# A change to a kernel

A Trainium2 kernel in raw Bass. Each change is traced through the code before it is run; then its result is given, and at the end why.

## The inputs

From the reference program:

~~~python
kernel_name = 'mk_prb_d1_jaxref_r4_4902b3'
_drawn_inputs = setup_inputs
def setup_inputs(seed: int=0):
    np.random.seed(seed)
    _w = jnp.asarray
    def _L0_attn_setup():
        import jax, jax.numpy as jnp
        import numpy as np
        DIM = 256
        H = 16
        HD = DIM // H // 2
        LAMBDA_INIT = 0.8 - 0.6 * float(np.exp(-0.3 * 0))
        EPS = 1e-05
        def _rms_norm(x, w, eps):
            return x * jax.lax.rsqrt(jnp.mean(jnp.square(x), axis=-1, keepdims=True) + eps) * w
        key = jax.random.key(seed)
        ks = jax.random.split(key, 9)
        B, N = (4, 1024)
        return {'x': jax.random.normal(ks[0], (B, N, DIM), jnp.float32), 'w_qkv': jax.random.normal(ks[1], (3 * DIM, DIM), jnp.float32) * 0.02, 'w_proj': jax.random.normal(ks[2], (DIM, DIM), jnp.float32) * 0.02, 'b_proj': jnp.zeros((DIM,), jnp.float32), 'lambda_q1': jax.random.normal(ks[3], (HD,), jnp.float32) * 0.1, 'lambda_k1': jax.random.normal(ks[4], (HD,), jnp.float32) * 0.1, 'lambda_q2': jax.random.normal(ks[5], (HD,), jnp.float32) * 0.1, 'lambda_k2': jax.random.normal(ks[6], (HD,), jnp.float32) * 0.1, 'sub_norm_w': jnp.ones((2 * HD,), jnp.float32)}
    _L0_attn_in = _L0_attn_setup()
    def _L0_ffn_setup():
        import jax, jax.numpy as jnp
        import numpy as np
        B, S, D, E, F = (4, 512, 256, 8, 1024)
        key = jax.random.key(seed)
        k0, k1, k2, k3 = jax.random.split(key, 4)
        x = jax.random.normal(k0, (B, S, D), dtype=jnp.float32)
        wg = jax.random.normal(k1, (D, E), dtype=jnp.float32) * 0.02
        w_gate = jax.random.normal(k2, (E, D, F), dtype=jnp.float32) * 0.02
        w_down = jax.random.normal(k3, (E, F, D), dtype=jnp.float32) * 0.02
        return {'x': x, 'wg': wg, 'w_gate': w_gate, 'w_down': w_down}
    _L0_ffn_in = _L0_ffn_setup()
    _d = {'L0_attn_x': _L0_attn_in['x'], 'L0_attn_w_qkv': _L0_attn_in['w_qkv'], 'L0_attn_w_proj': _L0_attn_in['w_proj'], 'L0_attn_b_proj': _L0_attn_in['b_proj'], 'L0_attn_lambda_q1': _L0_attn_in['lambda_q1'], 'L0_attn_lambda_k1': _L0_attn_in['lambda_k1'], 'L0_attn_lambda_q2': _L0_attn_in['lambda_q2'], 'L0_attn_lambda_k2': _L0_attn_in['lambda_k2'], 'L0_attn_sub_norm_w': _L0_attn_in['sub_norm_w'], 'L0_ffn_wg': _L0_ffn_in['wg'], 'L0_ffn_w_gate': _L0_ffn_in['w_gate'], 'L0_ffn_w_down': _L0_ffn_in['w_down']}
    _x0 = _d['L0_attn_x']
    _d['L0_attn_x'] = jax.random.normal(jax.random.fold_in(jax.random.key(seed), 1), (4, 1024, 256), dtype=_x0.dtype)
    del _x0
    return _d
def setup_inputs(seed=0):
    import zlib
    import numpy as np
    out = dict(_drawn_inputs(seed))
    spreads = {'L0_attn_b_proj': (0.0, 0.1), 'L0_attn_sub_norm_w': (1.0, 0.2)}
    factors = {'L0_attn_lambda_q1': 64.0,
     'L0_attn_lambda_k1': 64.0,
     'L0_attn_lambda_q2': 8.0,
     'L0_attn_lambda_k2': 8.0}
    for name, (base, spread) in spreads.items():
        noise = np.random.default_rng([zlib.crc32(name.encode()), seed]).standard_normal(out[name].shape)
        drawn = base * np.exp(spread * noise) if base else spread * noise
        out[name] = jnp.asarray(drawn.astype(out[name].dtype))
    for name, factor in factors.items():
        out[name] = (out[name] * factor).astype(out[name].dtype)
    return out
~~~

## The kernel

This version passes the check below. Parts that the changes do not touch are left out, as marked.

~~~python
from contextlib import ExitStack
import numpy as np
import concourse.bass as bass
from concourse import mybir
P = 128
F32 = mybir.dt.float32
F32R = mybir.dt.float32r
BF16 = mybir.dt.bfloat16
I32 = mybir.dt.int32
ALU = mybir.AluOpType
ACT = mybir.ActivationFunctionType
AX = mybir.AxisListType
B, N, D = 4, 1024, 256
H, HD = 16, 8
VW = 2 * HD
T = B * N
NT = T // P
TB = N // P
KC = D // P
E, F = 8, 1024
C = 2 * T // E
FC = F // P
G = B * H
NTERM = 6
STACK = NTERM * HD
NEG = 2
# ... lines 27 to 36 left out
KEYS = 64
# ... lines 38 to 42 left out
QUAD = 32
LAMBDA_INIT = 0.8 - 0.6 * float(np.exp(-0.3 * 0))
EPS = 1e-5
SCALE = float(HD) ** -0.5
ROOT_BITS = float(0x5F3759DF)
F32_MAX = float(np.finfo(np.float32).max)
# ... lines 49 to 51 left out
CH = 512
# ... lines 53 to 57 left out
TILES = E * C // P
GROUP = 8
BETWEEN = 18
# ... lines 61 to 66 left out
FIRST_CODE = 134 * 2 ** 7
# ... lines 68 to 70 left out
HALF = 64
SROWS = STACK + NEG
FULL = HALF + SROWS
PIECES = ((0, 25), (25, SROWS), (HALF, HALF + 25), (HALF + 25, FULL))
X_PIECES = 16
def build_program(nc, x, w_qkv_t, w_proj_t, b_proj, lambdas, norm_w, wg, w_gate, w_down, out):
    ctx = ExitStack()
    with ctx:
        def sb(name, shape, dt):
            return ctx.enter_context(nc.sbuf_tensor(name, shape, dt))
        def sem(name):
            return ctx.enter_context(nc.semaphore(name))
        q_stack = nc.dram_tensor("q_stack", (NPART, G, 2, HD, N), BF16, kind="Internal").ap()
        k_stack = nc.dram_tensor("k_stack", (NPART, G, 2, HD, N), BF16, kind="Internal").ap()
# ... lines 85 to 91 stand in the diff
        def at(name, columns, first):
            return nc.alloc_sbuf_tensor_at(name, [P, columns], F32, offset=slab_at + 4 * first)
        def rounded_at(name, columns, first):
            return nc.alloc_sbuf_tensor_at(name, [P, columns], F32R, offset=slab_at + 4 * first)
# ... lines 96 to 111 left out
        v_stage = [slab[:, first:first + V_STAGE].rearrange("p (h t w) -> p h t w", h=H, t=TB)
                   for slab, first in ((arena_v, 2 * W_PART), (arena_v, 2 * W_PART + V_STAGE), (arena_r, 4 * CH))]
        w_ring = [arena[:, 0:4 * W_PART].rearrange("p (w i n) -> p w i n", w=2, i=2) for arena in (arena_v, arena_x)]
        w_parts = [rounded_at(f"w_parts{s}", 4 * W_PART, first)[:, :].rearrange("p (w i n) -> p w i n", w=2, i=2)
                   for s, first in ((0, SLAB_X + SLAB_T), (1, 0))]
# ... lines 117 to 122 left out
        w_qk = sb("w_qk", [P, KC, 2 * D], F32)
        max_qk = [qk_ring[:, k] for k in range(MAX_SLOTS)]
        score_qk = [later_slots[:, k] for k in range(SCORE_SLOTS)]
        w_v_router = sb("w_v_router", [P, KC, D + E], F32)
        w_proj = sb("w_proj", [P, KC, D], F32)
        b_sb = sb("b_sb", [P, D], F32)
# ... lines 129 to 134 left out
        half_factor = sb("half_factor", [P, 2], F32)
        ident = sb("ident", [P, P], F32)
        ident_bf = sb("ident_bf", [P, P], BF16)
# ... lines 138 to 143 stand in the diff
        rstd = sb("rstd", [P, NT], F32)
        logits = sb("logits", [P, NT, E], F32)
        lg_work = sb("lg_work", [P, NT, E], F32)
        lg_rest = sb("lg_rest", [P, NT, E], F32)
        expert_m8 = sb("expert_m8", [P, E], F32)
        token_code = sb("token_code", [P, 2, NT], BF16)
        top = sb("top", [P, 2, NT], F32)
        choice_m8 = sb("choice_m8", [P, 2, NT], F32)
        mask = sb("mask", [P, 2, NT, E], F32)
        mask_bf = sb("mask_bf", [P, 2, NT, E], BF16)
        earlier = sb("earlier", [P, 2, NT + 1, E], BF16)
# ... lines 155 to 158 left out
        loc = sb("loc", [P, 2, NT], F32)
        keep = sb("keep", [P, 2, NT], F32)
        slot = sb("slot", [P, 2, NT], F32)
# ... lines 162 to 168 stand in the diff
        numbers = arena_x[:, 0:2 * W_PART].bitcast(BF16).rearrange("p (n k) -> p n k", n=P)
        low_side = arena_x[:, 2 * W_PART:4 * W_PART].bitcast(BF16).rearrange("p (n k) -> p n k", n=P)
        tile_side = arena_r[:, 4 * CH:8 * CH].bitcast(BF16).rearrange("p (n k) -> p n k", n=TILES)
# ... lines 172 to 174 left out
        rows_out = slabs_r[:, 2, :].rearrange("p (s t d) -> p s t d", s=2, t=4)
# ... lines 176 to 185 left out
        gathered = sb("gathered", [P, 2, 2, D], F32)
# ... lines 187 to 194 left out
        proj_parts = rounded_at("proj_parts", 2 * KC * D, SLAB_X + SLAB_T + SLAB_V + 8 * CH)[:, :].rearrange(
            "p (i k n) -> p i k n", i=2, k=KC)
        banks = ctx.enter_context(nc.psum_tensor("banks", [P, 8, CH], F32))
# ... lines 198 to 200 left out
        OT_BANK = 5
        FIRST_ROWS_BANK, ROWS_BANK = 6, 2
        DOWN_BANK = 6
# ... lines 204 to 209 stand in the diff
        small_in = sem("small_in")
        consts = sem("consts")
        w_proj_ready = sem("w_proj_ready")
        dve_step = sem("dve_step")
# ... lines 214 to 224 left out
        xn_out = sem("xn_out")
        code_step = sem("code_step")
        numbers_ready = sem("numbers_ready")
# ... lines 228 to 233 stand in the diff
        middle_ready = sem("middle_ready")
        parts_ready = sem("parts_ready")
        parts_out = [sem(f"parts_out{i}") for i in range(PARTS)]
# ... lines 237 to 253 left out
        down_psum = sem("down_psum")
        down_copied = sem("down_copied")
        rows_stored = [sem(f"rows_stored{i}") for i in range(2)]
# ... lines 257 to 280 left out
        x_again = [sem(f"x_again{i}") for i in range(B)]
        gather_in = [sem(f"gather_in{i}") for i in range(2)]
        acc_ready = sem("acc_ready")
# ... lines 284 to 298 left out
        ROOT_HEADS = ((0, H), (H, 2 * H), (2 * H, 3 * H), (3 * H, G - 4), (G - 4, G))
# ... lines 300 to 359 left out
        def _(sp):
            w_columns = w_qkv_t.rearrange("(k p) n -> p k n", p=P)
            sp.dma_start(w_v_router[:, :, D:D + E], wg.rearrange("(k p) e -> p k e", p=P)).then_inc(w_v_in, 16)
            for i in range(NT // LN_CHUNK):
# ... lines 364 to 367 left out
                if i == 0:
                    sp.dma_start(w_v_router[:, :, 0:D], w_columns[:, :, 2 * D:3 * D]).then_inc(w_v_in, 16)
            sp.dma_start(w_qk[:], w_columns[:, :, 0:2 * D]).then_inc(w_qk_in, 16)
# ... lines 371 to 374 left out
            def load_gate(e, s):
                sp.dma_start(w_ring[s][:, 0, LO].rearrange("p (k f) -> p k f", k=KC), w_gate[bass.ds(e, 1)].rearrange("e (k p) f -> p (e k) f", p=P)).then_inc(gate_in[s], 16)
# ... lines 377 to 384 left out
            for b in range(B - 1):
                store_rows(b)
            store_v(0)
            store_rows(B - 1)
            load_gate(0, 0)
            for b in range(1, B):
                store_v(b)
            def load_run(g, s, plane, run):
# ... lines 393 to 395 left out
                if plane == 0:
                    rows = q_stack[part:part + 1, g, s].broadcast_to([terms, HD, N])
                else:
                    rows = k_stack[0:terms, g, s]
                sp.dma_start(to, rows).then_inc(max_in[g % MAX_SLOTS], 16)
# ... lines 401 to 413 left out
            def load_score_piece(g, piece):
                k = g % SCORE_SLOTS
                first, last = PIECES[piece]
# ... lines 417 to 420 left out
                sp.dma_start(score_qk[k][first:last], full_stack[g, first:last]).then_inc(score_in[k], 16)
# ... lines 422 to 424 left out
            def neg_rows_in(g):
                k = g % MAX_SLOTS
                sp.wait_ge(neg_turned, g + 1)
                if g < EARLY_HEADS:
                    for s in range(2):
                        rows = max_qk[k][HALF * s + STACK:HALF * s + SROWS, 0, :].rearrange("r (t b i) -> r t b i", b=P // QUAD, i=QUAD)
                        for b in range(P // QUAD):
                            first = QUAD * b + NEG * TB * s
                            sp.dma_start(rows[:, :, b, :], neg_blocks[first:first + NEG * TB, g % 2, :]).then_inc(neg_in[k], 16)
                else:
                    for b in range(P // QUAD):
                        first = HALF * (1 - b // 2) + STACK
                        rows = max_qk[k][first:first + NEG, 0, :].rearrange("r (u b i) -> r u b i", b=2, i=QUAD)
                        sp.dma_start(rows[:, :, b % 2, :], neg_blocks[QUAD * b:QUAD * (b + 1), g % 2, :]).then_inc(neg_in[k], 16)
            def store_piece(g, piece):
                k = g % MAX_SLOTS
                first, last = PIECES[piece]
                if piece == 0:
                    sp.wait_ge(neg_in[k], neg_landed(g))
                sp.dma_start(full_stack[g, first:last], max_qk[k][first:last]).then_inc(full_out[k], 16)
            def load_down(e, s):
                sp.dma_start(w_ring[s][:, 1, LO].rearrange("p (f d) -> p f d", f=FC), w_down[bass.ds(e, 1)].rearrange("e (k p) d -> p (e k) d", p=P)).then_inc(down_in[s], 16)
            def chunk(rows, n):
                return rows[bass.ds(n * CH, CH), :].rearrange("(t p) d -> p t d", p=P)
            for b in range(B):
                for m in range(4):
# ... lines 451 to 454 left out
                    sp.dma_start(stack[:, g0:g0 + H // 2].rearrange("j g s d n -> (g s d) j n"), parts[:, n % PARTS]).then_inc(parts_out[n % PARTS], 16)
                    if n == 2:
                        sp.wait_ge(v_out[0], 32)
# ... lines 458 to 463 stand in the diff
                            sp.wait_ge(parts_out[s], stored_by(s, s))
                    if HEAD_AT <= n < HEAD_AT + 4:
                        load_plane(0, (n - HEAD_AT) // 2, (n - HEAD_AT) % 2)
            for s in range(PARTS):
                sp.wait_ge(parts_out[s], stored_by(4 * B - 1, s))
# ... lines 469 to 471 left out
            def expert_step(n):
# ... lines 473 to 482 left out
                if n < SLOTS:
                    for half in range(2):
                        load_v_half(n, half)
# ... lines 486 to 493 stand in the diff
                    load_down(e + 2, e % 2)
                for h in range(late_heads.start):
                    if join_chunk(h) == n:
                        for piece in range(len(PIECES)):
                            store_piece(h, piece)
            for n in range(2 * E):
                expert_step(n)
            X_TILES = NT // X_PIECES
            def load_x(j):
                tiles = slice(X_TILES * j, X_TILES * (j + 1))
                sp.dma_start(acc[:, tiles, :], x_tiles[:, tiles, :]).then_inc(x_again[j * B // X_PIECES], 16)
            def max_runs(g, h, phase, phases):
                runs = [(s, plane, run) for s in range(2) for plane in range(2) for run in range(len(RUNS))]
                share = len(runs) // len(phases)
                at = phases.index(phase)
                if at == 0:
# ... lines 510 to 515 stand in the diff
                    if neg_turn_step(h) // STEPS + 1 == g and phase == 0:
                        neg_rows_in(h)
                    if store_step(h) == g:
                        if h < G - 4 and 1 <= phase <= 4:
                            store_piece(h, phase - 1)
                        if h >= G - 4 and phase == 1:
                            for piece in range(len(PIECES)):
                                store_piece(h, piece)
                for h in range(SCORE_SLOTS, G):
                    if score_load_step(h) == g:
                        if h < G - 4 and phase >= 4:
                            load_score_piece(h, phase - 4)
                        if h >= G - 4 and phase in (4, 5):
                            for piece in range(2 * (phase - 4), 2 * (phase - 3)):
                                load_score_piece(h, piece)
                if 1 <= g <= G - SLOTS:
                    if phase == 2:
                        sp.wait_ge(pv_done, KG * g)
                        load_v_half(g - 1 + SLOTS, 0)
                    if phase == 3:
                        load_v_half(g - 1 + SLOTS, 1)
                for h in range(late_heads.start):
                    if g == 0 and join_chunk(h) + 1 >= 2 * E and phase < 4:
                        max_runs(g, h + MAX_SLOTS, phase, (0, 1, 2, 3))
# ... lines 540 to 545 stand in the diff
            def attention_step(g):
                for phase in range(PHASES):
                    attention_phase(g, phase)
# ... lines 549 to 551 left out
                sp.wait_ge(y_ready, t + OUT_TILES)
                sp.dma_start(out_tiles[:, t:t + OUT_TILES, :], acc[:, t:t + OUT_TILES, :]).then_inc(stored, 16)
            sp.wait_ge(stored, 16 * NT // OUT_TILES)
# ... lines 555 to 560 stand in the diff
                                    base=0, pattern=[[-1, P]], channel_multiplier=1).then_inc(consts, 1)
            nc.gpsimd.affine_select(out=ident_bf[:], in_=zeros, compare_op=ALU.not_equal, fill=1.0,
                                    base=0, pattern=[[-1, P]], channel_multiplier=1).then_inc(consts, 1)
            nc.gpsimd.affine_select(out=before[:], in_=zeros, compare_op=ALU.is_ge, fill=1.0,
                                    base=0, pattern=[[-1, P]], channel_multiplier=1).then_inc(consts, 1)
            nc.gpsimd.iota(expert_m8[:], pattern=[[1, E]], base=-E, channel_multiplier=0,
                           allow_small_or_imprecise_dtypes=True).then_inc(consts, 1)
# ... lines 568 to 570 left out
            nc.gpsimd.iota(token_code[:, :, 0:1], pattern=[[0, 2], [0, 1]], base=P, channel_multiplier=1,
                           allow_small_or_imprecise_dtypes=True).then_inc(code_step, 1)
            for k in range(5):
# ... lines 574 to 579 stand in the diff
                s = n % 2
                if n >= 2:
                    pool.wait_ge(rows_t_psum, n - 1)
                for t in range(4):
                    nc.gpsimd.indirect_dma_start(
                        out=rows_in[:, s, t, :], out_offset=None, in_=token_rows,
                        in_offset=bass.IndirectOffsetOnAxis(ap=token_i[:, 4 * n + t:4 * n + t + 1], axis=0)).then_inc(rows_in_s[s], 16)
            pool.wait_ge(xn_out, 16 * B)
            pool.wait_ge(xt_psum, KC * NT // 4)
            for i in range(4):
                nc.gpsimd.iota(numbers[:, i * P // 4:(i + 1) * P // 4, :], pattern=[[1, P // 4], [0, 2 * NT]], base=i * P // 4,
                               channel_multiplier=0, allow_small_or_imprecise_dtypes=True).then_inc(numbers_ready, 1)
            pool.wait_ge(map_ready, 1)
            for n in range(2):
                find_rows(n)
            for s in range(PARTS):
                pool.wait_ge(parts_out[s], stored_by(4 * B - 1, s))
            pool.wait_ge(qk_psum, 4 * B)
            def scale_heads(g):
                pool.wait_ge(inv_ready, g + 1)
                nc.gpsimd.tensor_tensor(inv_sum[:], inv_sum[:], half_factor[:].unsqueeze(2).broadcast_to([P, 2, TB]),
                                        ALU.mult).then_inc(lam_applied, 1)
                pool.wait_ge(lam_applied, g + 1)
                nc.gpsimd.tensor_tensor(o_scaled[:], o_turned_sb[:, :, :, 0:VW],
                                        inv_sum[:].unsqueeze(3).broadcast_to([P, 2, TB, VW]), ALU.mult).then_inc(scaled_ready, 1)
                pool.wait_ge(scaled_ready, g + 1)
                nc.gpsimd.tensor_tensor(o_head[:], o_scaled[:, 0], o_scaled[:, 1], ALU.add).then_inc(o_summed, 1)
# ... lines 607 to 609 left out
            def square_sums(g):
# ... lines 611 to 614 left out
                nc.gpsimd.tensor_tensor(o_square[:], head, head, ALU.mult).then_inc(sq_step, 1)
                w, n = VW // 2, 1
                while w > 1:
                    pool.wait_ge(sq_step, 4 * g + n)
                    nc.gpsimd.tensor_tensor(o_square[:, :, 0:w], o_square[:, :, 0:w], o_square[:, :, w:2 * w],
                                            ALU.add).then_inc(sq_step, 1)
                    w, n = w // 2, n + 1
                pool.wait_ge(sq_step, 4 * g + n)
                nc.gpsimd.tensor_tensor(sq_sum[:, TB * g:TB * (g + 1)], o_square[:, :, 0], o_square[:, :, 1],
                                        ALU.add).then_inc(sq_ready, 1)
            def add_bias(t):
# ... lines 626 to 642 stand in the diff
                for c in range(2):
                    pool.wait_ge(pool_step, 2 * u + 1 + c)
                    if c == 0:
                        pool.wait_ge(xb_ready, u + 1)
                    else:
                        pool.wait_ge(acc_ready, 2 * u + 1)
                    nc.gpsimd.tensor_tensor(acc[:, u, :], acc[:, u, :], gathered[:, u % 2, c, :],
                                            ALU.add).then_inc(acc_ready, 1)
            def refine_root(k):
                z, y, step = square[:, root_columns(k)], inv_rms[:, root_columns(k)], newton[:, root_columns(k)]
                pool.wait_ge(estimated, k + 1)
                for i in range(3):
                    a, b = (-0.5, 1.5) if i < 2 else (-0.5 * VW ** 0.5, 1.5 * VW ** 0.5)
                    done = ROOT_STEPS * k + 4 * i
                    nc.gpsimd.tensor_tensor(step, z, y, ALU.mult).then_inc(root_step, 1)
                    pool.wait_ge(root_step, done + 1)
                    nc.gpsimd.tensor_tensor(step, step, y, ALU.mult).then_inc(root_step, 1)
                    pool.wait_ge(root_step, done + 2)
                    nc.gpsimd.tensor_scalar(step, step, a, b, ALU.mult, ALU.add).then_inc(root_step, 1)
                    pool.wait_ge(root_step, done + 3)
                    nc.gpsimd.tensor_tensor(y, y, step, ALU.mult).then_inc(root_step, 1)
                    pool.wait_ge(root_step, done + 4)
                nc.gpsimd.tensor_tensor(y, y, in_range[:, root_columns(k)], ALU.mult).then_inc(root_step, 1)
            def normalize_heads(k):
                first, last = ROOT_HEADS[k]
                heads = att[:, :, first:last, :]
                factors = inv_rms[:, root_columns(k)].rearrange("p (h t) -> p t h", h=last - first)
                pool.wait_ge(root_step, ROOT_STEPS * (k + 1))
                nc.gpsimd.tensor_tensor(heads, heads, factors.unsqueeze(3).broadcast_to([P, TB, last - first, VW]),
                                        ALU.mult).then_inc(normed, 1)
            def split_projection():
# ... lines 674 to 676 left out
                nc.gpsimd.tensor_tensor(proj_parts[:, LO], w_proj[:], proj_parts[:, HI].bitcast(F32), ALU.subtract).then_inc(proj_split, 1)
            def neg_split(g):
# ... lines 679 to 683 left out
                pool.wait_ge(neg_joined, g + 1)
                if g >= 2:
                    pool.wait_ge(neg_turned, g - 1)
# ... lines 687 to 692 stand in the diff
                                        ALU.subtract).then_inc(hidden_ready, 1)
            def next_weights_low(n):
                s, which = 1 - n // 2 % 2, n % 2
                pool.wait_ge(w_high, n + 1)
                nc.gpsimd.tensor_tensor(w_parts[s][:, which, LO], w_ring[s][:, which, LO], w_parts[s][:, which, HI].bitcast(F32),
                                        ALU.subtract).then_inc(w_low, 1)
            for n in range(2 * E):
# ... lines 700 to 702 left out
                    if join_chunk(h) == n:
                        neg_split(h)
                for f in range(2, FC):
# ... lines 706 to 713 stand in the diff
                        neg_split(h)
                if g + 1 in ROOT_AT:
                    refine_root(ROOT_AT.index(g + 1))
                    normalize_heads(ROOT_AT.index(g + 1))
                scale_heads(g)
                square_sums(g)
                t, c = divmod(g, 2)
                if c == 0:
# ... lines 722 to 728 stand in the diff
            normalize_heads(len(ROOT_AT))
            combine(NT - 1)
        @block.scalar
        def _(act):
# ... lines 733 to 736 left out
            def copy_v(n):
# ... lines 738 to 741 left out
                nc.scalar.copy(v_stage[b % 3][:, :, t, 0:VW], banks[:, 4 + n % 4, 0:D].rearrange("p (h w) -> p h w", h=H))
                nc.scalar.copy(logits[:, n, :], banks[:, 4 + n % 4, D:D + E]).then_inc(v_copied, 1)
            act.wait_ge(consts, 9)
            deviation(0)
            for quad in range(NT // 4 + 1):
                if quad % (LN_CHUNK // 4) == 0 and 4 * quad + LN_CHUNK < NT:
                    deviation(4 * quad // LN_CHUNK + 1)
                if quad < NT // 4:
                    for n in range(KC * quad, KC * (quad + 1)):
                        act.wait_ge(xt_psum, n + 1)
                        nc.scalar.copy(xn_t[:, n % KC, quad * CH:(quad + 1) * CH], banks[:, n % 4, :]).then_inc(xt_ready, 1)
# ... lines 753 to 756 left out
            def rows_t_high(n):
                act.wait_ge(rows_t_psum, n + 1)
                for c in range(KC):
                    nc.scalar.copy(rows_parts[:, HI, c, :], banks[:, rows_bank(n) + c, :]).then_inc(rows_high, 1)
            def part1(n):
# ... lines 762 to 765 left out
                nc.scalar.activation(parts[:, s, 0, :], banks[:, qk_bank(n):qk_bank(n) + 2, :].rearrange("p a n -> p (a n)"),
# ... lines 767 to 775 left out
            for n in range(4 * B):
# ... lines 777 to 779 left out
                if n + 1 < 4 * B:
# ... lines 781 to 798 left out
            for n in range(2 * E):
                for f in range(FC):
                    act.wait_ge(gate_psum, FC * n + f + 1)
                    nc.scalar.activation(hidden[:, LO, f, :], banks[:, f % 2, :], ACT.Gelu).then_inc(gelu_done, 1)
                    act.wait_ge(gelu_done, FC * n + f + 3)
                    nc.scalar.copy(hidden_parts[:, HI, f, :], hidden[:, LO, f, :]).then_inc(hidden_high, 1)
                    if n == 0 and f == 1:
                        middle(4 * B - 1)
                if n // 2 + 1 < E:
                    next_weights_high(n)
                if n + 1 < 2 * E:
# ... lines 810 to 812 left out
            def attention_step(g):
                for i in range(STEPS):
# ... lines 815 to 818 left out
                    nc.scalar.activation(probs[:, kg % PSLOTS, qh, :], banks[:, st_bank(STEPS * g + i), :],
# ... lines 820 to 828 left out
        def _(dve):
            chain = [0]
            def link(ins):
                chain[0] += 1
                ins.then_inc(dve_step, 1)
                dve.wait_ge(dve_step, chain[0])
            def mean_variance(i):
# ... lines 836 to 839 left out
                link(last)
                for t in tiles:
                    last = nc.vector.bn_aggr(mean_var[:, t, :], stats[:, t, :])
                link(last)
                var = mean_var[:, LN_CHUNK * i:LN_CHUNK * (i + 1), 1]
                nc.vector.tensor_scalar(var, var, EPS, None, ALU.add).then_inc(var_ready, 1)
            def normalize(i):
                tiles = slice(LN_CHUNK * i, LN_CHUNK * (i + 1))
                dve.wait_ge(std_ready, i + 1)
                link(nc.vector.reciprocal(rstd[:, tiles], std[:, tiles]))
                for t in range(LN_CHUNK * i, LN_CHUNK * (i + 1)):
                    nc.vector.tensor_scalar(xn[:, t, :], xn[:, t, :], mean_var[:, t, 0:1], rstd[:, t:t + 1],
                                            ALU.subtract, ALU.mult).then_inc(xn_ready, 1)
# ... lines 853 to 858 left out
            link(nc.vector.tensor_tensor(lam_prod[:], lam_in[:, 0::2, :], lam_in[:, 1::2, :], ALU.mult))
            nc.vector.tensor_reduce(lam_sum[:], lam_prod[:], AX.X, ALU.add).then_inc(lam_ready, 1)
            for k in range(KC):
                nc.vector.tensor_scalar(w_proj[:, k, :], w_proj[:, k, :], norm_sb[:, 0:1], 1.0 - LAMBDA_INIT,
                                        ALU.mult, ALU.mult).then_inc(w_proj_ready, 1)
            dve.wait_ge(consts, 10)
            def over_experts(ap, tiles):
                return ap.unsqueeze(2).broadcast_to([P, tiles, E])
            m8 = expert_m8[:].unsqueeze(1).broadcast_to([P, GROUP, E])
            def choose(c, lg, tiles):
                work = lg_work[:, tiles, :]
                link(nc.vector.tensor_reduce(top[:, c, tiles], lg, AX.X, ALU.max))
                link(nc.vector.tensor_tensor(work, lg, over_experts(top[:, c, tiles], GROUP), ALU.is_equal))
                link(nc.vector.tensor_tensor(work, work, m8, ALU.mult))
                link(nc.vector.tensor_reduce(choice_m8[:, c, tiles], work, AX.X, ALU.min))
                link(nc.vector.tensor_tensor(mask[:, c, tiles, :], m8, over_experts(choice_m8[:, c, tiles], GROUP), ALU.is_equal))
            for i in range(NT // GROUP):
# ... lines 876 to 878 left out
                link(nc.vector.scalar_tensor_tensor(out=lg_rest[:, tiles, :], in0=mask[:, 0, tiles, :], scalar=-3.0e38,
                                                    in1=logits[:, tiles, :], op0=ALU.mult, op1=ALU.add))
                choose(1, lg_rest[:, tiles, :], tiles)
                link(nc.vector.tensor_copy(mask_bf[:, :, tiles, :], mask[:, :, tiles, :]))
                for t in range(GROUP * i, GROUP * (i + 1)):
                    last = nc.vector.tensor_tensor(earlier[:, :, t + 1, :], earlier[:, :, t, :], mask_bf[:, :, t, :], ALU.add)
                    if t + 1 < NT:
                        link(last)
            last.then_inc(mask_ready, 1)
            link(nc.vector.tensor_tensor(lg_rest[:], logits[:], over_experts(top[:, 0, :], NT), ALU.subtract))
            nc.vector.tensor_tensor(gate_exp[:], top[:, 1, :], top[:, 0, :], ALU.subtract).then_inc(exp_in, 1)
            def split_rest(n):
                s = n % 2
                dve.wait_ge(part1_ready, n + 1)
                nc.vector.scalar_tensor_tensor(out=rest[:, s, :], in0=banks[:, qk_bank(n):qk_bank(n) + 2, :].rearrange("p a n -> p (a n)"),
                                               scalar=SCALE if n % 4 < 2 else 1.0, in1=parts[:, n % PARTS, 0, :],
                                               op0=ALU.mult, op1=ALU.subtract).then_inc(rest_ready, 1)
            def split_low(n):
                dve.wait_ge(middle_ready, n + 1)
                nc.vector.tensor_tensor(parts[:, n % PARTS, 2, :], rest[:, n % 2, :], parts[:, n % PARTS, 1, :],
                                        ALU.subtract).then_inc(parts_ready, 1)
            def find_slots():
                dve.wait_ge(count_psum, 1)
                link(nc.vector.tensor_tensor(where, banks[:, WHERE_BANK, :].rearrange("p (c t e) -> p c t e", c=2, t=NT), mask[:], ALU.mult))
                link(nc.vector.tensor_reduce(loc[:], where, AX.X, ALU.add))
                link(nc.vector.tensor_scalar(keep[:], loc[:], float(C), None, ALU.is_lt))
# ... lines 905 to 911 stand in the diff
                nc.vector.scalar_tensor_tensor(out=low_bf[:], in0=slot_tile[:], scalar=-float(P), in1=slot[:],
                                               op0=ALU.mult, op1=ALU.add)
                link(nc.vector.scalar_tensor_tensor(out=tile_bf[:], in0=slot_tile[:], scalar=1.0, in1=keep[:],
                                                    op0=ALU.add, op1=ALU.mult))
            def over(ap, rows):
                return ap[:].rearrange("p c t -> p (c t)").unsqueeze(1).broadcast_to([P, rows, 2 * NT])
            HALF_S, QUARTER = TILES // 2, P // 4
            def tile_is(h):
                rows = slice(h * HALF_S, (h + 1) * HALF_S)
                nc.vector.tensor_tensor(tile_side[:, rows, :], numbers[:, rows.start + 1:rows.stop + 1, :], over(tile_bf, HALF_S),
# ... lines 922 to 928 stand in the diff
            def low_is(q):
                rows = slice(q * QUARTER, (q + 1) * QUARTER)
                nc.vector.tensor_tensor(low_side[:, rows, :], numbers[:, rows, :], over(low_bf, QUARTER),
                                        ALU.is_equal).then_inc(sides_ready, 1)
            def find_tokens():
# ... lines 934 to 940 stand in the diff
                    nc.vector.tensor_tensor(rows_parts[:, LO, c, :], banks[:, rows_bank(n) + c, :], rows_parts[:, HI, c, :].bitcast(F32),
                                            ALU.subtract).then_inc(rows_t_ready, 1)
            def first_weights_low(which):
                dve.wait_ge(first_high, which + 1)
                nc.vector.tensor_tensor(w_parts[0][:, which, LO], w_ring[0][:, which, LO], w_parts[0][:, which, HI].bitcast(F32),
                                        ALU.subtract).then_inc(first_low, 1)
            for n in range(4 * B):
# ... lines 948 to 964 left out
                if n + 1 < 4 * B:
# ... lines 966 to 970 left out
            def choice_gates():
                dve.wait_ge(exp_out, 3)
                link(nc.vector.tensor_reduce(gate_sum[:], lg_rest[:], AX.X, ALU.add))
                link(nc.vector.reciprocal(gates[:, 0, :], gate_sum[:]))
                link(nc.vector.tensor_tensor(gates[:, 1, :], gate_exp[:], gates[:, 0, :], ALU.mult))
                link(nc.vector.tensor_tensor(gate_sum[:], gates[:, 0, :], gates[:, 1, :], ALU.add))
                link(nc.vector.tensor_scalar(gate_sum[:], gate_sum[:], 1e-9, None, ALU.max))
                link(nc.vector.reciprocal(gate_exp[:], gate_sum[:]))
                for c in range(2):
                    link(nc.vector.tensor_tensor(gates[:, c, :], gates[:, c, :], gate_exp[:], ALU.mult))
                link(nc.vector.tensor_tensor(lam_diff[:], lam_exp[:, 1:2], lam_exp[:, 0:1], ALU.subtract))
                nc.vector.memset(half_factor[:, 0:1], O_DOWN)
                link(nc.vector.tensor_scalar(half_factor[:, 1:2], lam_diff[:], -LAMBDA_INIT, O_DOWN, ALU.add, ALU.mult))
                link(nc.vector.tensor_tensor(gates[:], gates[:], keep[:], ALU.mult))
            def smax(m):
# ... lines 986 to 990 left out
                nc.vector.tensor_reduce(halves[:, :, j // 2], banks[:, smax_bank(m):smax_bank(m) + 2, :],
                                        AX.X, ALU.max, negate=True).then_inc(smax_done, 1)
            def half_max(n):
# ... lines 994 to 997 left out
                nc.vector.tensor_reduce(row_half[:, g % 2, h, u:u + 1], banks[:, half_bank(n), :],
# ... lines 999 to 1013 left out
            def down_sum(n, t):
                bank = DOWN_BANK + t % 2
                dve.wait_ge(down_psum, 4 * n + t + 1)
                nc.vector.tensor_reduce(rows_out[:, n % 2, t, :], banks[:, bank, :].rearrange("p (i d) -> p d i", i=2), AX.X,
                                        ALU.add).then_inc(down_copied, 1)
            def expert_step(n):
                e, s = n // 2, n % 2
                first = BETWEEN * n
# ... lines 1022 to 1024 left out
                for j in range(3):
                    smax(first + j)
                if n == 0:
                    split_low(4 * B - 1)
                for j in range(3, 6):
                    smax(first + j)
                for h in range(late_heads.start):
                    if join_chunk(h) == n:
                        neg_turn(h)
                for j in range(6, 12):
                    smax(first + j)
# ... lines 1036 to 1042 stand in the diff
                down_sum(n, 1)
                down_sum(n, 2)
                for j in range(15, 18):
                    smax(first + j)
                down_sum(n, 3)
                if n == 0:
                    choice_gates()
            for n in range(2 * E):
                expert_step(n)
            dve.wait_ge(down_copied, 8 * E)
            nc.vector.memset(o_columns(), 0.0).then_inc(o_cleared, 1)
            def o_turn(g):
                dve.wait_ge(pv_done, KG * (g + 1))
# ... lines 1056 to 1060 left out
            def estimate_root(k):
# ... lines 1062 to 1064 left out
                link(nc.vector.tensor_scalar(square[:, columns], sq_sum[:, columns], EPS * VW * O_DOWN ** 2, None, ALU.add))
                nc.vector.tensor_scalar(inv_rms[:, columns].bitcast(I32), square[:, columns].bitcast(I32), -0.5, ROOT_BITS,
                                        ALU.mult, ALU.add).then_inc(estimated, 1)
            def add_projected(t):
                dve.wait_ge(acc_ready, 2 * t + 2)
                dve.wait_ge(y_psum, t + 1)
                nc.vector.tensor_tensor(acc[:, t, :], banks[:, Y_BANKS[t % 3], 0:D], acc[:, t, :], ALU.add).then_inc(y_ready, 1)
# ... lines 1072 to 1090 left out
            def tile_low(t):
                dve.wait_ge(ot_copied, t + 1)
                nc.vector.tensor_tensor(o_parts[:, t % OT_SLOTS, LO], ot_bank(t), o_parts[:, t % OT_SLOTS, HI].bitcast(F32),
                                        ALU.subtract).then_inc(ot_ready, 1)
# ... lines 1095 to 1106 left out
        def _(pe):
            pe.wait_ge(consts, 4)
            def v_and_logits(quad):
                for n in range(4 * quad, 4 * quad + 4):
                    if n >= 4:
                        pe.wait_ge(v_copied, n - 3)
                    for c in range(KC):
                        mm = pe.matmul(banks[:, 4 + n % 4, 0:D + E], xn_t[:, c, n * P:(n + 1) * P], w_v_router[:, c, :],
                                       start=(c == 0), stop=(c == KC - 1))
                    mm.then_inc(v_psum, 1)
            for quad in range(NT // 4 + 1):
                if quad < NT // 4:
                    pe.wait_ge(xn_ready, 4 * quad + 4)
                    for n in range(KC * quad, KC * (quad + 1)):
                        if n >= 4:
                            pe.wait_ge(xt_ready, n - 3)
                        for i in range(4):
                            mm = pe.transpose(banks[:, n % 4, i * P:(i + 1) * P],
# ... lines 1125 to 1131 left out
            def count_earlier():
                pe.wait_ge(mask_ready, 1)
                counts = banks[:, WHERE_BANK, :]
                pe.matmul(counts, before[:], mask_bf[:].rearrange("p c t e -> p (c t e)"), start=True, stop=False)
                pe.matmul(counts, ones_bf[:, 0:P], earlier[:, :, 0:NT, :], start=False, stop=False)
                pe.matmul(counts[:, NT * E:2 * NT * E], ones_bf[:, 0:P], earlier[:, 0, NT, :].unsqueeze(1).broadcast_to([P, NT, E]),
# ... lines 1138 to 1195 left out
            def smax_matmuls(m):
                g, j = divmod(m, 2 * TB)
                qt, h = j // 2, j % 2
                for s in range(2):
                    rows = slice(HALF * s, HALF * s + STACK)
# ... lines 1201 to 1203 left out
            def half_scores(n):
# ... lines 1205 to 1209 left out
                for c in range(2):
                    for s in range(2):
                        rows = slice(HALF * s, HALF * s + STACK)
# ... lines 1213 to 1217 left out
            def scores_t(g, kg, qh):
                i = 2 * kg + qh
                pe.wait_ge(exp_done, STEPS * g + i + 1)
                for c in range(2):
                    for s in range(2):
                        rows = slice(HALF * s, HALF * s + SROWS)
# ... lines 1224 to 1228 left out
            def pv(g, kg):
# ... lines 1230 to 1233 left out
                for c in range(4):
                    columns = slice(c % 2 * CH // 2, (c % 2 + 1) * CH // 2)
                    for s in range(2):
                        rows = slice(KEYS * s, KEYS * (s + 1))
# ... lines 1238 to 1241 left out
            def down_tile(n, f, t):
# ... lines 1243 to 1246 left out
                if t >= 2 and f == 0:
                    pe.wait_ge(down_copied, 4 * n + t - 1)
# ... lines 1249 to 1253 left out
                if f == FC - 1:
                    mm.then_inc(down_psum, 1)
            def expert_step(n):
                e = n // 2
                if n % 2 == 0:
                    if e == 0:
                        pe.wait_ge(rest_ready, 4 * B - 1)
# ... lines 1261 to 1266 left out
                for f in range(FC):
# ... lines 1268 to 1273 left out
                    if n == 0 and f == 0:
                        pe.wait_ge(rest_ready, 4 * B)
# ... lines 1276 to 1313 left out
            pe.wait_ge(down_copied, 8 * E)
# ... lines 1315 to 1391 left out
~~~

## The check

Each version is built for the chip and then run in the instruction-level simulator with its race detector on. The run must end, and the outputs must be finite and agree with the reference within bounds. A version can fail by a data race, a semaphore race, a deadlock, NaN or inf, wrong values, a read of memory that it has not written, or a refusal by the build. The simulator fills memory that was never written with NaN and refuses most reads of bytes that still belong to an earlier tile.

## Change 1, to the kernel above

~~~diff
--- before.py
+++ after.py
@@ -85,7 +85,7 @@
         full_stack = nc.dram_tensor("full_stack", (G, FULL, 2, N), BF16, kind="Internal").ap()
         v_heads = nc.dram_tensor("v_heads", (G, P, TB, VP), F32, kind="Internal").ap()
         token_rows = nc.dram_tensor("token_rows", (T, D), F32, kind="Internal").ap()
-        expert_rows = nc.dram_tensor("expert_rows", (E * C, D), F32, kind="Internal").ap()
+        chosen_rows = nc.dram_tensor("chosen_rows", (2 * T + E * C, D), F32, kind="Internal").ap()
         SLAB_X, SLAB_T, SLAB_V, SLAB_R = NT * D, KC * T, 2 * W_PART + 2 * H * TB * VP, 3 * 4 * CH
         slab_at = -(-nc.sbuf_base // 32) * 32
         sb("slab", [P, SLAB_X + SLAB_T + SLAB_V + SLAB_R], F32)
@@ -138,6 +138,7 @@
         before = sb("before", [P, P], BF16)
         ones_bf = sb("ones_bf", [P, N], BF16)
         zeros = slabs_r[:, 2, CH:CH + P]
+        no_row = sb("no_row", [P, D], F32)
         stats = sb("stats", [P, NT, 6], F32)
         mean_var = sb("mean_var", [P, NT, 2], F32)
         std = sb("std", [P, NT], F32)
@@ -162,7 +163,9 @@
         slot_tile = sb("slot_tile", [P, 2, NT], F32)
         low_bf = sb("low_bf", [P, 2, NT], BF16)
         tile_bf = sb("tile_bf", [P, 2, NT], BF16)
-        slot_i = sb("slot_i", [P, 2, NT], I32)
+        second = sb("second", [P, TILES], F32)
+        spare = sb("spare", [P, TILES], F32)
+        target_i = sb("target_i", [P, TILES], I32)
         token = sb("token", [P, TILES], F32)
         unused = sb("unused", [P, 1], F32)
         token_i = sb("token_i", [P, TILES], I32)
@@ -204,6 +207,7 @@
         WHERE_BANK, MAP_BANK = 6, 7
         OT_TURN_BANK, Y_BANKS = 2, (0, 7, 5)
         LEAD = 2
+        CLEAR_FROM = 8
         x_in = [sem(f"x_in{i}") for i in range(4)]
         w_v_in = sem("w_v_in")
         w_qk_in = sem("w_qk_in")
@@ -228,6 +232,9 @@
         sides_ready = sem("sides_ready")
         map_psum = sem("map_psum")
         map_ready = sem("map_ready")
+        spare_ready = sem("spare_ready")
+        no_row_ready = sem("no_row_ready")
+        rows_cleared = sem("rows_cleared")
         qk_psum = sem("qk_psum")
         part1_ready = sem("part1_ready")
         rest_ready = sem("rest_ready")
@@ -458,6 +465,12 @@
                         for s in (1, 2):
                             sp.wait_ge(v_out[s], 16)
                         load_down(0, 0)
+                    if n >= CLEAR_FROM:
+                        rows = 2 * T // (4 * B - CLEAR_FROM)
+                        first = rows * (n - CLEAR_FROM)
+                        sp.wait_ge(no_row_ready, 1)
+                        sp.dma_start(chosen_rows[first:first + rows].rearrange("(j p) d -> p j d", p=P),
+                                     no_row[:].unsqueeze(1).broadcast_to([P, rows // P, D])).then_inc(rows_cleared, 16)
                     if n == HEAD_AT:
                         sp.wait_ge(ones_set, 1)
                         for s in (0, 2):
@@ -486,8 +499,6 @@
                 for h in range(late_heads.start):
                     if join_chunk(h) == n:
                         neg_rows_in(h)
-                sp.wait_ge(down_copied, 4 * n + 4)
-                sp.dma_start(chunk(expert_rows, n), rows_out[:, s]).then_inc(rows_stored[s], 16)
                 if s == 1 and e + 2 < E:
                     sp.wait_ge(down_psum, 4 * n + 4)
                     load_gate(e + 2, e % 2)
@@ -510,6 +521,13 @@
                     free_for_max(h)
                 for s, plane, run in runs[share * at:share * (at + 1)]:
                     load_run(h, s, plane, run)
+            def load_chosen(t):
+                if t == 0:
+                    for s in range(2):
+                        sp.wait_ge(rows_stored[s], 64 * E)
+                if t >= 2:
+                    sp.wait_ge(acc_ready, 2 * (t - 1))
+                sp.dma_start(gathered[:, t % 2], chosen_rows[0:2 * T].rearrange("(c t p) d -> t p c d", c=2, p=P)[t]).then_inc(gather_in[t % 2], 16)
             def attention_phase(g, phase):
                 from_first(sp, st_psum, STEPS * g + STEPS // PHASES * phase)
                 for h in late_heads:
@@ -540,6 +558,8 @@
                 for h in late_heads:
                     if store_step(h) == g and h + MAX_SLOTS < G and phase >= 5:
                         max_runs(g, h + MAX_SLOTS, phase, (5, 6, 7))
+                if g % 2 == 1 and phase == 6:
+                    load_chosen(g // 2)
                 for j in range(X_PIECES):
                     if (g, phase) == ((0, 2 * j) if j < X_PIECES // B else (j, 0)):
                         load_x(j)
@@ -555,6 +575,7 @@
         @block.gpsimd
         def _(pool):
             nc.gpsimd.memset(zeros, 0.0).then_inc(consts, 1)
+            nc.gpsimd.memset(no_row[:], 0.0).then_inc(no_row_ready, 1)
             nc.gpsimd.memset(ones_bf[:], 1.0).then_inc(consts, 1)
             pool.wait_ge(consts, 2)
             nc.gpsimd.affine_select(out=ident[:], in_=zeros, compare_op=ALU.not_equal, fill=1.0,
@@ -574,6 +595,10 @@
                 pool.wait_ge(code_step, k + 1)
                 nc.gpsimd.tensor_scalar(token_code[:, :, 2 ** k:2 ** (k + 1)], token_code[:, :, 0:2 ** k], 2.0 ** 2 ** k, None,
                                         ALU.mult).then_inc(code_step, 1)
+            pool.wait_ge(code_step, 6)
+            nc.gpsimd.tensor_scalar(token_code[:, 1, :], token_code[:, 1, :], 2.0 ** NT, None, ALU.mult).then_inc(code_step, 1)
+            nc.gpsimd.iota(spare[:], pattern=[[P, TILES]], base=2 * T, channel_multiplier=1,
+                           allow_small_or_imprecise_dtypes=True).then_inc(spare_ready, 1)
             for k in range(MAX_SLOTS):
                 nc.gpsimd.memset(max_qk[k], 1.0).then_inc(ones_set, 1)
             def find_rows(n):
@@ -626,17 +651,8 @@
                 if t % TB == 0:
                     pool.wait_ge(x_again[t // TB], 16 * X_PIECES // B)
                 nc.gpsimd.tensor_tensor(acc[:, t, :], acc[:, t, :], b_sb[:], ALU.add).then_inc(xb_ready, 1)
-            def gather(t, c):
-                if t == 0 and c == 0:
-                    for s in range(2):
-                        pool.wait_ge(rows_stored[s], 16 * E)
-                if t >= 2:
-                    pool.wait_ge(acc_ready, 2 * (t - 1))
-                nc.gpsimd.indirect_dma_start(
-                    out=gathered[:, t % 2, c, :], out_offset=None, in_=expert_rows,
-                    in_offset=bass.IndirectOffsetOnAxis(ap=slot_i[:, c, t:t + 1], axis=0)).then_inc(gather_in[t % 2], 16)
             def combine(u):
-                pool.wait_ge(gather_in[u % 2], 32 * (u // 2 + 1))
+                pool.wait_ge(gather_in[u % 2], 16 * (u // 2 + 1))
                 for c in range(2):
                     nc.gpsimd.tensor_scalar(gathered[:, u % 2, c, :], gathered[:, u % 2, c, :],
                                             gates[:, c, u:u + 1], None, ALU.mult).then_inc(pool_step, 1)
@@ -687,6 +703,16 @@
                 nc.gpsimd.tensor_tensor(high, whole, one, ALU.mult).then_inc(neg_ready, 1)
                 pool.wait_ge(neg_ready, 2 * g + 1)
                 nc.gpsimd.tensor_tensor(low, whole, high, ALU.subtract).then_inc(neg_ready, 1)
+            def scatter_rows(n):
+                s = n % 2
+                if n == 0:
+                    pool.wait_ge(map_ready, 2)
+                    pool.wait_ge(rows_cleared, 16 * (4 * B - CLEAR_FROM))
+                for t in range(4):
+                    pool.wait_ge(down_copied, 4 * n + t + 1)
+                    nc.gpsimd.indirect_dma_start(
+                        out=chosen_rows, out_offset=bass.IndirectOffsetOnAxis(ap=target_i[:, 4 * n + t:4 * n + t + 1], axis=0),
+                        in_=rows_out[:, s, t, :], in_offset=None).then_inc(rows_stored[s], 16)
             def hidden_low(n, f):
                 pool.wait_ge(hidden_high, FC * n + f + 1)
                 nc.gpsimd.tensor_tensor(hidden_parts[:, LO, f, :], hidden[:, LO, f, :], hidden_parts[:, HI, f, :].bitcast(F32),
@@ -706,8 +732,11 @@
                     hidden_low(n, f)
                 if n // 2 + 1 < E:
                     next_weights_low(n)
+                if n > 0:
+                    scatter_rows(n - 1)
                 if n + 2 < 2 * E:
                     find_rows(n + 2)
+            scatter_rows(2 * E - 1)
             for g in range(G):
                 for h in late_heads:
                     if (g == 0 or invert_step(g - 1) < join_step(h)) and join_step(h) <= invert_step(g):
@@ -722,7 +751,6 @@
                     if t > 0:
                         combine(t - 1)
                     add_bias(t)
-                gather(t, c)
                 if g == PROJ_SPLIT_AT:
                     split_projection()
             refine_root(len(ROOT_AT))
@@ -905,7 +933,6 @@
                 link(nc.vector.tensor_scalar(loc[:], loc[:], float(C - 1), None, ALU.min))
                 link(nc.vector.tensor_scalar(slot[:], choice_m8[:], float(E), float(C), ALU.add, ALU.mult))
                 link(nc.vector.tensor_tensor(slot[:], slot[:], loc[:], ALU.add))
-                nc.vector.tensor_copy(slot_i[:], slot[:])
                 link(nc.vector.tensor_scalar(slot_tile[:], slot[:], 0.5 - P / 2, 1.0 / P, ALU.add, ALU.mult))
                 link(nc.vector.tensor_scalar(slot_tile[:], slot_tile[:], TO_INTEGER, None, ALU.add))
                 link(nc.vector.tensor_scalar(slot_tile[:], slot_tile[:], TO_INTEGER, None, ALU.subtract))
@@ -922,7 +949,7 @@
                                         ALU.is_equal).then_inc(sides_ready, 1)
             def tile_tokens(h):
                 rows = slice(h * HALF_S, (h + 1) * HALF_S)
-                dve.wait_ge(code_step, 6)
+                dve.wait_ge(code_step, 7)
                 dve.wait_ge(sides_ready, 6)
                 nc.vector.tensor_tensor(tile_side[:, rows, :], tile_side[:, rows, :], over(token_code, HALF_S),
                                         ALU.mult).then_inc(sides_ready, 1)
@@ -934,7 +961,14 @@
                 dve.wait_ge(map_psum, 1)
                 link(nc.vector.tensor_scalar(token[:], banks[:, MAP_BANK, 0:TILES].bitcast(I32), FIRST_CODE * 2.0 ** 16, 2.0 ** -16,
                                              ALU.max, ALU.mult))
-                nc.vector.tensor_scalar(token_i[:], token[:], -float(FIRST_CODE), None, ALU.add).then_inc(map_ready, 1)
+                link(nc.vector.tensor_scalar(token[:], token[:], -float(FIRST_CODE), None, ALU.add))
+                link(nc.vector.tensor_scalar(second[:], token[:], float(T), float(T), ALU.is_ge, ALU.mult))
+                nc.vector.tensor_tensor(token_i[:], token[:], second[:], ALU.subtract).then_inc(map_ready, 1)
+                dve.wait_ge(spare_ready, 1)
+                dve.wait_ge(map_ready, 1)
+                link(nc.vector.tensor_scalar(second[:], banks[:, MAP_BANK, 0:TILES], 0.0, None, ALU.is_equal))
+                link(nc.vector.tensor_tensor(spare[:], second[:], spare[:], ALU.mult))
+                nc.vector.tensor_tensor(target_i[:], token[:], spare[:], ALU.add).then_inc(map_ready, 1)
             def rows_t_low(n):
                 for c in range(KC):
                     dve.wait_ge(rows_high, KC * n + c + 1)
@@ -1036,7 +1070,7 @@
                 if n + 1 < 2 * E:
                     rows_t_low(n + 1)
                 if n >= 2:
-                    dve.wait_ge(rows_stored[s], 16 * e)
+                    dve.wait_ge(rows_stored[s], 64 * e)
                 down_sum(n, 0)
                 for j in range(12, 15):
                     smax(first + j)
~~~

### Trace

1. Diff, in order.
- `expert_rows` (8192 rows) becomes `chosen_rows`, 2·4096 + 8192 = 16384 rows of 256 F32.
- New SBUF: `no_row` [P,256]; `second`, `spare`, `target_i` [P,64]; `slot_i` goes.
- `CLEAR_FROM = 8`; semaphores `spare_ready`, `no_row_ready`, `rows_cleared`.
- SP clears rows 0..8191 at n = 8..15.
- SP loses its `down_copied` wait and the store of `rows_out`.
- SP gains `load_chosen(t)` at odd g, phase 6.
- Pool: memset of `no_row`, scaling of the second `token_code` plane, iota of `spare`.
- Pool: `gather` removed; `combine` waits 16 per use; `scatter_rows` added.
- DVE: `slot_i` copy removed, `code_step` 7, new index arithmetic, `rows_stored` 64·e.

2. Space: `no_row` adds 1024 bytes per partition, and the three [P,64] arrays add 768 against 256 removed: 1536 net. The total cannot be formed from the printed lines.

3. Token codes. The first plane holds (128+p)·2^t, whose bf16 bits are (134+t)·128+p. Multiplying plane 1 by 2^32 adds 32·128 = 4096 = T. The top exponent field is 134+63 = 197, below 255, so the value is finite and the int32 view positive. `code_step` reaches 1+5 = 6, then 7, and the DVE waits for 7. Pool waits for 6 before the in-place multiply. The code is exact in bf16.

4. Decoding. The integer is scaled by 2^-16, at most 17152+8191, exact in fp32. `second` is T when token ≥ 4096, so `token_i` lies in 0..4095. The chain uses `link` between dependent operations. An empty slot gives bank value 0, clamps to token 0, and gets `spare` = 8192+128·j+p. The largest is 16383, inside the tensor. A filled slot has `spare` 0 and targets c·4096+token. Each slot holds one pair and each kept pair has one slot, so indices do not repeat. That satisfies the Trainium skill's DMA rule that scatter indices be unique within one DMA.

5. `second` is rewritten after `token_i` read it: `dve.wait_ge(map_ready, 1)` closes that. `spare` is read after `spare_ready`.

6. Does MAP_BANK (7) get overwritten before the new `is_equal` reads it? Pool starts `find_rows(0)` on `map_ready` 1, and `FIRST_ROWS_BANK = 6` with `rows_bank(n) + c` puts the first transposes in banks 6 and 7. The transposes need the gathered rows. Whether PE also waits on a later DVE increment is in omitted lines. `pe.wait_ge(rest_ready, 4 * B - 1)` shows PE follows the DVE's `split_rest` sequence, and a later such increment would cover the linked read. This stays a risk, not a demonstrated race.

7. Clearing. rows = 8192/8 = 1024; n=8 clears 0..1023, n=11 3072..4095, n=15 7168..8191. Source and destination both have shape [128, 8, 256]; a repeating source is allowed. `no_row_ready` orders the memset. Pool waits for `rows_cleared` 16·8 = 128, the full total, so shared increments cannot mislead it. Dropped pairs read zeros, and `gates` is multiplied by `keep`, so no NaN arises there.

8. Scatter. At n=0 `map_ready` 2 covers `target_i`. For t, `down_copied` 4n+t+1 covers that quarter of `rows_out`. Each call adds 4·16 = 64. DVE at n=2 waits `rows_stored[0]` ≥ 64, at n=9 `rows_stored[1]` ≥ 256, at n=15 ≥ 448. In each case exactly the earlier scatters of that half can have incremented, so the full count is meant. `rows_out` is SBUF, legal for DMA.

9. Cycle? Pool step n runs `hidden_low(n)`, then `scatter_rows(n-1)`, needing `down_sum(n-1,3)`. DVE `down_sum(n,0)` needs `scatter_rows(n-2)`, issued in Pool step n-1. DVE `rows_t_low(n+1)` needs rows from `find_rows(n+1)`, issued in Pool step n-1 after `scatter_rows(n-2)`. Each of these edges goes to an earlier step. The last `scatter_rows(15)` waits for 64, met by step 15 of the DVE.

10. Load back. SP at g=1, phase 6 waits 64·8 = 512 on both semaphores: 8 chunks × 64 each. So all scatters, and through Pool all clears, have landed. `load_chosen(2)` waits `acc_ready` 2, which is `combine(0)` complete; t=31 waits 60, `combine(29)`. `gathered[:, t%2]` and the source [t] both have shape [128,2,256]. `combine(u)` waits 16·(u//2+1), matching one DMA per use. Increments for u+2 cannot arrive before `combine(u)`. SP at g=2t+1 waits on Pool work from g=2t-2, so no loop appears.

11. Removed SP wait: `down_copied, 4 * n + 4`. For weight reloads, `sp.wait_ge(down_psum, 4 * n + 4)` is still there. After n=15 it also ordered `load_x(0)` at (0,0) after the last expert matmuls. `w_parts[1]` is placed at slab offset 0, and if `acc` shares it, early loads would race. `from_first(sp, st_psum, ...)` precedes phase 0; its name suggests waiting for at least the first scores, and PE has `pe.wait_ge(down_copied, 8 * E)` printed before its final part. The body of `from_first` and the placement of `acc` are omitted, so no failure follows.

12. Removed Pool wait: `rows_stored` in `gather(0, 0)`. `proj_parts` starts at 8·CH in the R slab, over `rows_out` half 0. `split_projection` runs after `combine(0)` if PROJ_SPLIT_AT ≥ 2, and `combine(0)` waits `gather_in[0]`, which follows the 512 wait. The constant and the writer of the HI half are omitted. The other removed wait, `acc_ready`, moved to SP.

13. `zeros` and `no_row` do not overlap in name, and `consts` counts are unchanged: the new memset uses its own semaphore.

14. Weighing: counts, indices and loops close on printed lines. The riskiest access is the late read of bank 7, followed by `load_x` without the old wait. The new scatter into `chosen_rows` is closed by `pool.wait_ge(rows_cleared, 16 * (4 * B - CLEAR_FROM))` and the 512 waits. The forecast is a pass, with a data race as the most likely alternative.

Verdict before the run: it passes the check (chance of passing: 72 in 100).

### Result

The version failed with a data race.

~~~text
PsumBankConflict: PSUM bank conflict (core 0): PE WRITE(banks) and the earlier DVE READ(banks) both use PSUM bank 7, partitions 0-31, and nothing orders them: the earlier instruction is DVE instruction #239 and engine PE is only synchronized with DVE instructions through #238.
Prior Instruction I-12123 : DVE TensorScalarPtr wait:S[map_ready]>=1 out=[dt.float32@second_set:[[64, 128], [1, 64]]] in=[dt.float32@banks_set+3584:[[4096, 128], [1, 64]], 0] op0=AluOpType.is_equal reverse0=False op1=AluOpType.bypass reverse1=False apply_transpose=False is_tensor_scalar_addr=False is_scalar_tensor_tensor=False is_tensor_tensor_scan=False negate_second_output=False  update:S[dve_step]++1
Current Instruction I-17180 :  PE Matmult out=[dt.float32@banks_set+3584:[[4096, 128], [1, 128]]] in=[dt.float32@ident_set:[[128, 128], [1, 128]], dt.float32@arena_r_52_set+128:[[6144, 128], [1, 128]]] start_tensor_calc=True stop_tensor_calc=True is_transpose=True tile_size=(128, 128) tile_position=(0, 0) 
Prior Instruction Traceback:
  File
~~~

## Trying a fix

Step 6 names it: the earlier access, DVE #239, is the `is_equal` on bank 7, and PE's transpose is ordered only through #238, likely the `token_i` write. The bank must be read completely before `map_ready` 1 releases `find_rows(0)`; moving the read also spares PE a new wait.

~~~diff
--- before.py
+++ after.py
@@ -963,10 +963,10 @@
                                              ALU.max, ALU.mult))
                 link(nc.vector.tensor_scalar(token[:], token[:], -float(FIRST_CODE), None, ALU.add))
+                dve.wait_ge(spare_ready, 1)
+                link(nc.vector.tensor_scalar(second[:], banks[:, MAP_BANK, 0:TILES], 0.0, None, ALU.is_equal))
+                link(nc.vector.tensor_tensor(spare[:], second[:], spare[:], ALU.mult))
                 link(nc.vector.tensor_scalar(second[:], token[:], float(T), float(T), ALU.is_ge, ALU.mult))
                 nc.vector.tensor_tensor(token_i[:], token[:], second[:], ALU.subtract).then_inc(map_ready, 1)
-                dve.wait_ge(spare_ready, 1)
                 dve.wait_ge(map_ready, 1)
-                link(nc.vector.tensor_scalar(second[:], banks[:, MAP_BANK, 0:TILES], 0.0, None, ALU.is_equal))
-                link(nc.vector.tensor_tensor(spare[:], second[:], spare[:], ALU.mult))
                 nc.vector.tensor_tensor(target_i[:], token[:], spare[:], ALU.add).then_inc(map_ready, 1)
             def rows_t_low(n):
~~~

Both reads of bank 7 are now linked before the `token_i` write, so the gather that feeds PE follows them. `second` is reused only after the linked multiply. Pool issues the iota behind `spare_ready` before it waits for `map_ready`, so no cycle arises, and no count or space changes. A fault hidden behind the first remains possible in `scatter_rows`, the clears or the left-out placement of `acc`, but a pass is more likely. Chance of passing: 80 in 100.

The patched version failed with a data race.

~~~text
RaceCondition: Single-core race (core 0)
WRITE(arena_x_49) without proper synchronization with prior op READ(w_parts1_55) which is PE instruction #2640, but this WRITE is only synchronized with PE instructions through #2637. The current op is SDMA packets on HWDGE queue of SP (qSPDynamicHW) engines 0,1,2,3,4,5,6,7,8,9,10,11,12,13,14,15 (#502 on engine 0).
Prior Instruction I-20235 :  PE Matmult out=[dt.float32@banks_set+512:[[4096, 128], [1, 512]]] in=[dt.float32r@rows_parts_56_set+1024:[[2048, 128], [1, 512]], dt.float32r@w_parts1_55_set+384:[[8192, 128], [1, 128]]] start_tensor_calc=False stop_tensor_calc=False tile_size=(128, 128) tile_position=(0, 0) 
[cut]
~~~

### A second try, on top of the first

The first fault is gone; another, raised in step 11, now shows. PE #2640 reads `w_parts1` at +384 and writes bank 1, which fits gate chunk f = 3 of an odd expert. An SP DMA then writes `arena_x`, ordered only behind PE #2637; the rest is cut. `w_parts[1]` starts at slab offset 0, likely shared with `acc`, and `load_x(0)` fills its first 512 columns. For e + 2 < E, `down_psum` guards reloads; after n = 15 only the removed `down_copied` wait did, and `from_first` at step 0 likely adds nothing. Restoring that wait per step returns every order that left-out SP lines may use. Pool lost its `rows_stored` wait too, while `proj_parts` overlays `rows_out`; it returns with the new count, 64 * E.

~~~diff
--- before.py
+++ after.py
@@ -500,4 +500,5 @@
                     if join_chunk(h) == n:
                         neg_rows_in(h)
+                sp.wait_ge(down_copied, 4 * n + 4)
                 if s == 1 and e + 2 < E:
                     sp.wait_ge(down_psum, 4 * n + 4)
@@ -738,4 +739,6 @@
                     find_rows(n + 2)
             scatter_rows(2 * E - 1)
+            for s in range(2):
+                pool.wait_ge(rows_stored[s], 64 * E)
             for g in range(G):
                 for h in late_heads:
~~~

At n = 15 SP again waits for `down_copied` 64, so every expert matmul precedes `load_x(0)`. Pool waits for 8 chunks of 64 increments, 512 per semaphore, all already issued, so neither wait closes a cycle. DVE's `down_sum(n)` needs only scatters from Pool's earlier step, never a later SP load. What remains is a hidden fault in the gathered layout or in later loads; the restored orders make a pass likely. Chance of passing: 84 in 100.

The patched version passed the check.

The run confirms both fixes together, though not on a chip. The order that the removed `down_copied` wait gave was needed. That the racing write is `load_x(0)` is inferred, since the message is cut. The per-step wait orders more than `load_x(0)` needs and gives up SP's freedom to run ahead; by the printed code, a wait for `down_psum` at 8 * E before that load should do. Pool's wait was never tested alone; it and the placement of `acc` guess at left-out lines. "needs only scatters" is false: `down_sum` also waits for `down_psum`.

## Why change 1 failed

Two engines' accesses to one PSUM bank and quadrant need an order, as the message says and the Trainium skill's PSUM page says for the chip. Before the change, the `token_i` write followed the last read of the bank.

The second rule is the same for SBUF: a DMA that overwrites bytes under another name must follow their last reader. SP's `down_copied` wait had supplied that order.

On a chip an actual overlap would raise PSUM_COLLISION and could spoil the targets. The row gathers between release and transpose take DMA time, so whether the two would meet is unclear (not run).

The trace in hindsight. Step 6 asked the right question but left it open. It cited `pe.wait_ge(rest_ready, 4 * B - 1)`, but that wait stands in PE's `expert_step`, and nothing checked that it precedes the first row transposes. It offered a possible later increment as cover without finding one. Step 14 rightly ranked this read as the riskiest access, yet the forecast of a pass rested on that unproved order. Step 5 accepted the self-wait for `second`, correctly, but it has no bearing on the bank.

Step 11 named the early `load_x(0)` as a second risk and let it go because the lines that would settle it were left out. It leaned on the name of `from_first` and on a wait in PE, though SP's first call passes a count of 0. The second run showed a race of that kind, and the patched version, with the wait restored, passed. The recounted numbers of steps 3, 4, 8 and 10 hold.

To carry over. When a change adds an access to a PSUM bank after the increment that lets other engines proceed, follow that increment to the next access of the same bank and quadrant by another engine, and require an order that covers the new access itself. When it removes a wait, find the later accesses that the wait ordered, DMAs included, and require that each still has an order after the earlier accesses to the same bytes that it conflicts with.
